# A change to a kernel

A Trainium2 kernel in raw Bass. Each change is traced through the code before it is run; then its result is given, and at the end why.

## The inputs

The reference program's inputs, by name, type and shape:

~~~text
L0_attn_hidden_states: float32 [1, 2048, 256]
L0_attn_w_qkv: float32 [768, 256]
L0_attn_w_o: float32 [256, 256]
L0_ffn_Wg: float32 [16, 256]
L0_ffn_balance_bias: float32 [16]
L0_ffn_W1: float32 [16, 256, 128]
L0_ffn_W2: float32 [16, 128, 256]
L1_attn_W: float32 [256, 768]
L1_attn_b: float32 [768]
L1_ffn_w_router: float32 [256, 16]
L1_ffn_we1: float32 [16, 256, 128]
L1_ffn_we3: float32 [16, 256, 128]
L1_ffn_we2: float32 [16, 128, 256]
L1_ffn_ws1: float32 [256, 512]
L1_ffn_ws3: float32 [256, 512]
L1_ffn_ws2: float32 [512, 256]
~~~

## The kernel

This version passes the check below. Parts that the changes do not touch are left out, as marked.

~~~python
from contextlib import ExitStack
import concourse.bass as bass
from concourse import mybir
ALU = mybir.AluOpType
ACT = mybir.ActivationFunctionType
F32 = mybir.dt.float32
BF16 = mybir.dt.bfloat16
I32 = mybir.dt.int32
U32 = mybir.dt.uint32
AX_X = mybir.AxisListType.X
P = 128
S = 2048
D = 256
T = S // P
KH = D // P
CH = 512
C = S // CH
TC = CH // P
# ... lines 19 to 22 left out
E = 16
HID = 128
HS = 512
TOP0, TOP1 = 2, 4
# ... lines 27 to 32 stand in the diff
PARTS = 3
Q_PART = [0, 0, 0, 1, 1, 2]
# ... lines 35 to 39 left out
class Steps:
    def __init__(self, eng, sem):
        self.eng, self.sem, self.n = eng, sem, 0
    def __call__(self, instruction):
        instruction.then_inc(self.sem, 1)
        self.n += 1
    def sync(self):
        self.eng.wait_ge(self.sem, self.n)
    def then(self, instruction):
        self(instruction)
        self.sync()
class Memory:
    def __init__(self, nc, ctx):
        self.nc, self.ctx = nc, ctx
    def sb(self, name, shape, dt=F32):
        return self.ctx.enter_context(self.nc.sbuf_tensor(name, shape, dt))
    def ps(self, name, shape, dt=F32):
        return self.ctx.enter_context(self.nc.psum_tensor(name, shape, dt))
    def sem(self, name):
        return self.ctx.enter_context(self.nc.semaphore(name))
    def scratch(self, name, shape, dt=F32):
        return self.nc.dram_tensor(name, shape, dt, kind="Internal").ap()
# ... lines 62 to 74 left out
def norm_stats(dve, step, x, stat, c, std_wanted):
    tiles = range(c * TC, (c + 1) * TC)
# ... lines 77 to 82 left out
    dve.tensor_scalar(stat["var"][:, c * TC:(c + 1) * TC], stat["mv"][:, c * TC:(c + 1) * TC, 1], EPS, None,
                      ALU.add).then_inc(std_wanted, 1)
# ... lines 85 to 89 left out
def route(dve, step, r, scores, top, tiles, eps, factor, masks_ready, ranks_ready, ranks, slots_ready, ranks_read=None):
# ... lines 91 to 125 left out
    count, before, total, rank = r["count"], r["before"], r["total"], r["ps_rank"]
# ... lines 127 to 155 left out
    step.then(dve.tensor_tensor(count[:, :, :], rank.rearrange("p (i e) -> p e i", e=E),
                                before[:, :, :], ALU.add))
    yield
    for k in range(top):
        step.then(dve.tensor_tensor(r["any"][:, :, :], r["hot"][:, k, :, :],
# ... lines 161 to 167 stand in the diff
    yield
    step.then(dve.tensor_reduce(r["tilef"][:, 0:tiles], r["ended"][:, 0:tiles, :], AX_X, ALU.add))
    yield
    step.then(dve.tensor_scalar(r["tilef"][:, 0:tiles], r["tilef"][:, 0:tiles], float(E - 1), None, ALU.min))
    yield
    dve.tensor_copy(r["tile_e"][:, EPAD:EPAD + tiles], r["tilef"][:, 0:tiles]).then_inc(slots_ready, 1)
# ... lines 174 to 178 left out
PB = 4
def load_keys(eng, m, g, tokens, done):
    for t in range(TERMS):
        src = m.qk_parts[K_PART[t], D + g * HG * HD:D + (g + 1) * HG * HD, tokens]
        eng.dma_start(m.ks[g % 2][t * HD:(t + 1) * HD, :, tokens], src.rearrange("(h d) t -> d h t", d=HD)).then_inc(done, 16)
def load_queries(eng, m, g, c, done):
    for t in range(TERMS):
        src = m.qk_parts[Q_PART[t], g * HG * HD:(g + 1) * HG * HD, c * CH:(c + 1) * CH]
        eng.dma_start(m.qs[c][t * HD:(t + 1) * HD, :, :], src.rearrange("(h d) t -> d h t", d=HD)).then_inc(done, 16)
def load_first_group(eng, m, c):
    for n in range(4 * c, 4 * c + 4):
        eng.wait_ge(m.parts_out[n], 16)
    load_keys(eng, m, 0, slice(c * CH, (c + 1) * CH), m.first_in[c])
    load_queries(eng, m, 0, c, m.first_in[c])
CLEAR = 16
# ... lines 194 to 203 stand in the diff
    m.ident16 = m.sb("ident16", [P, P], BF16)
    m.ones_f = m.sb("ones_f", [P, P])
# ... lines 206 to 216 left out
    m.r = {
# ... lines 218 to 221 left out
        "total_i": m.sb("total_i", [P, E], I32), "end": m.sb("end", [P, E]),
        "slotf": m.sb("slotf", [P, TOP1, T]), "slot": m.sb("slot", [P, TOP1, T], U32),
        "ended": masks[0:1, :, :, :].rearrange("p k i e -> p (k i e)")[:, 0:NT1 * E].rearrange("p (t e) -> p t e", e=E),
        "tilef": m.sb("tilef", [1, NT1]), "tile_e": m.sb("tile_e", [1, EPAD + NT1 + 3 * EPAD], I32),
        "iota_e": m.iota_f[:, 0:E].unsqueeze(1), "iota_t": m.iota_f, "ones_e": m.ones_f[:, 0:E],
# ... lines 227 to 235 stand in the diff
FIRST_ROWS = 10
LOAD_AHEAD = 4
ROW_COST, TURN_COST, EXP_COST = 0.1, 1.0, 0.2
def attention_plan():
# ... lines 240 to 254 left out
    for n, pair in enumerate(pairs):
# ... lines 256 to 274 left out
    plan, done, debt = [], 0, 0.0
# ... lines 276 to 298 left out
    for slot in range(NT0 + 3):
# ... lines 300 to 316 left out
def stage_first(nc, m, a):
# ... lines 318 to 324 left out
    with ExitStack() as ctx:
        l = Memory(nc, ctx)
        qs, ks = m.qs, m.ks
        NPB = 6
# ... lines 329 to 333 left out
        XB = 4
        xs = l.sb("moe0_xs", [P, XB, D])
# ... lines 336 to 340 left out
        ys = l.sb("moe0_ys", [P, XB, D])
        yg = l.sb("moe0_yg", [P, 2, TOP0, D])
        ps_st = [l.ps(f"ps_st{b}", [P, 2, CH]) for b in range(2)]
        NSM = 3
        ps_row = [l.ps(f"ps_row{b}", [P, CH]) for b in range(NSM)]
        ps_o = l.ps("ps_o", [P, CH])
# ... lines 347 to 351 left out
        xt = m.xt
        xn, stat = m.xn, m.stat
        split = probs[:, NPB // 2:NPB, :, :].rearrange("p b h t -> p (b h t)").bitcast(BF16).rearrange(
            "p (b r t) -> p b r t", b=PB, r=PARTS)
        ps_t = [ps_row[b][:, 0:D].rearrange("p (k t) -> p k t", k=KH) for b in range(2)]
# ... lines 357 to 362 left out
        x_first = [l.sem(f"a_x_in{c}") for c in range(C)]
# ... lines 364 to 371 left out
        masks_ready, slots_ready = l.sem("a_masks_ready"), l.sem("a_slots_ready")
        consts, consts16, zero_ready = l.sem("a_consts"), l.sem("a_consts16"), l.sem("a_zero_ready")
        k_in = [l.sem(f"b_k_in{b}") for b in range(2)]
        q_in = [l.sem(f"b_q_in{c}") for c in range(C)]
# ... lines 376 to 380 left out
        step_sem, pool_sem = l.sem("b_dve"), l.sem("b_pool")
        dispatched = l.sem("b_dispatched")
        x_in = [l.sem(f"moe0_x_in{b}") for b in range(XB)]
        y_out = [l.sem(f"moe0_y_out{b}") for b in range(XB)]
        h_used, hid_ready = l.sem("moe0_h_used"), l.sem("moe0_hid_ready")
        masked = l.sem("b_masked")
        gathered = [l.sem(f"moe0_gathered{b}") for b in range(2)]
        summed = l.sem("moe0_summed")
# ... lines 389 to 396 left out
        def _(sp):
# ... lines 398 to 402 left out
            for c in range(C):
                sp.dma_start(m.x[:, c * TC:(c + 1) * TC, :],
                             a["x"][0, c * CH:(c + 1) * CH, :].rearrange("(i p) d -> p i d", p=P)).then_inc(x_first[c], 16)
            sp.wait_ge(consts16, 1)
            sp.dma_start(ks[0][KROWS:MROWS, :, :].rearrange("r h (j t) -> r (h j) t", t=P),
                         m.ones16[0:PARTS, :].unsqueeze(1).to_broadcast([PARTS, HG * T, P])).then_inc(ones_in[0], 16)
            for n in range(4 * C):
                c, o = n // 4, n % 4
                sp.wait_ge(low_ready, n + 1)
                sp.dma_start(m.qk_parts[:, o * P:(o + 1) * P, c * CH:(c + 1) * CH].rearrange("r p t -> p r t"),
                             split[:, n % PB, :, :]).then_inc(m.parts_out[n], 16)
                if c > 0 and o == 1:
                    load_first_group(sp, m, c - 1)
                if n == 4 * C - 3:
                    rows_out(0, 0)
            load_first_group(sp, m, C - 1)
            sp.wait_ge(qk_done, 4 * C)
            sp.dma_start(ks[1][KROWS:MROWS, :, :].rearrange("r h (j t) -> r (h j) t", t=P),
                         m.ones16[0:PARTS, :].unsqueeze(1).to_broadcast([PARTS, HG * T, P])).then_inc(ones_in[1], 16)
# ... lines 422 to 445 left out
        def _(pool):
            step = Steps(pool, pool_sem)
# ... lines 448 to 452 left out
            step(pool.affine_select(out=m.ident[:, :], in_=m.ident[:, :], compare_op=ALU.not_equal, fill=1.0,
                                    base=0, pattern=[[-1, P]], channel_multiplier=1))
            step(pool.iota(m.iota_i[:, 0:P], [[1, P]], base=0, channel_multiplier=0))
            pool.wait_ge(zero_ready, 1)
            step(pool.affine_select(out=m.before_f[:, :], in_=m.ones_f[:, :], compare_op=ALU.is_gt, fill=0.0,
                                    base=0, pattern=[[1, P]], channel_multiplier=-1))
            step(pool.affine_select(out=m.within[:, :].rearrange("p (e i) -> p e i", i=T),
                                    in_=m.ones_f[:, 0:1].unsqueeze(2).to_broadcast([P, E, T]),
                                    compare_op=ALU.is_gt, fill=0.0, base=0, pattern=[[0, E], [1, T]],
                                    channel_multiplier=0))
# ... lines 463 to 481 left out
            for u in plan:
                if u[0] == "exp":
# ... lines 484 to 498 left out
                    if k >= TC * c:
# ... lines 500 to 502 left out
                        pool.affine_select(out=corner, in_=corner, compare_op=ALU.is_ge, fill=keep, base=0,
                                           pattern=[[0, 2], [1, P]], channel_multiplier=-1).then_inc(masked, 1)
# ... lines 505 to 507 left out
                elif u[0] == "h":
# ... lines 509 to 513 left out
                    pool.tensor_tensor(hid[:, j % 2, :], h_tanh[:, j % 2, :], h_copy[:, j % 2, :],
                                       ALU.mult).then_inc(hid_ready, 1)
                elif u[0] == "y":
                    j = u[1]
                    pool.wait_ge(row_used, used(row_of["y", j]))
                    pool.dma_start(m.yd0[j * P:(j + 1) * P, :], ys[:, j % XB, :]).then_inc(y_out[j % XB], 16)
                elif u[0] == "fetch":
                    i = u[1]
                    if i == 0:
                        for b in range(XB):
                            pool.wait_ge(y_out[b], 16 * len(range(b, NT0, XB)))
                    if i >= 2:
                        pool.wait_ge(summed, (i - 1) * TOP0)
                    for k in range(TOP0):
                        pool.indirect_dma_start(out=yg[:, i % 2, k, :], out_offset=None, in_=m.yd0,
                                                in_offset=bass.IndirectOffsetOnAxis(m.r["slot"][:, k, i:i + 1], 0)
                                                ).then_inc(gathered[i % 2], 16)
        @block.scalar
        def _(act):
            def copy_output(at):
                g, c = exps[at][1:3]
                act.wait_ge(pv_done, (at + 1) // 2)
                act.copy(m.o_t[:, g, c * CH:(c + 1) * CH], ps_o[:, :]).then_inc(o_copied, 1)
# ... lines 537 to 540 left out
            act.dma_start(bias, a["balance_bias"].unsqueeze(0).to_broadcast([P, E])).then_inc(b_in, 16)
# ... lines 542 to 545 left out
            def turned_tokens(c):
                for i in range(c * TC, (c + 1) * TC):
                    act.wait_ge(t_done, i + 1)
                    act.copy(xt[:, :, i * P:(i + 1) * P], ps_t[i % 2]).then_inc(xt_ready, 1)
            def values_and_gate(c):
                for i in range(c * TC, (c + 1) * TC):
                    act.wait_ge(v_done, i + 1)
                    act.copy(m.v_all[:, i, :, 0:HD], ps_v[i % 2][:, 0:D].rearrange("p (h d) -> p h d", d=HD))
                    act.copy(scores[:, i, :], ps_v[i % 2][:, D:D + E]).then_inc(v_copied, 1)
            def high_and_mid(n):
                act.wait_ge(qk_done, n + 1)
                if n >= PB:
                    act.wait_ge(m.parts_out[n - PB], 16)
                act.copy(split[:, n % PB, 0, :], ps_qk[n % 2]).then_inc(high_ready, 1)
                act.wait_ge(rest_ready, n + 1)
                act.copy(split[:, n % PB, 1, :], rest[:, n % 2, :]).then_inc(mid_ready, 1)
            root(0)
            turned_tokens(0)
# ... lines 564 to 586 left out
            for u in plan:
                if u[0] == "exp":
                    g, c, k = u[1:4]
                    off = max(0, k - TC * c) * P
                    if at == NPB // 2:
                        for n in range(4 * C - PB, 4 * C):
                            act.wait_ge(m.parts_out[n], 16)
                    act.wait_ge(st_done, at + 1)
                    if at >= NPB:
                        act.wait_ge(pv_done, (at - NPB) // 2 + 1)
                    act.activation(probs[:, at % NPB, :, off:CH], ps_st[at % 2][:, :, off:CH], ACT.Exp,
                                   scale=HD ** -0.5).then_inc(exp_done, 1)
# ... lines 599 to 601 left out
                elif u[0] == "h":
                    j = u[1]
                    act.wait_ge(row_done, row_of["h", j] + 1)
                    if j >= 2:
                        act.wait_ge(hid_ready, j - 1)
                    bank = ps_row[row_of["h", j] % NSM]
                    act.activation(h_tanh[:, j % 2, :], bank[:, 0:HID], ACT.Tanh, scale=0.5)
                    act.copy(h_copy[:, j % 2, :], bank[:, 0:HID]).then_inc(h_used, 1)
            copy_output(len(exps) - 1)
        @block.vector
        def _(dve):
            step = Steps(dve, step_sem)
            turned, reduced, n = 0, 0, -1
            def rest_of(n):
# ... lines 616 to 618 left out
                dve.tensor_tensor(rest[:, n % 2, :], ps_qk[n % 2], split[:, n % PB, 0, :],
                                  ALU.subtract).then_inc(rest_ready, 1)
# ... lines 621 to 628 left out
            def before_plan():
# ... lines 630 to 648 left out
                dve.tensor_tensor(scores[:, :, :], scores[:, :, :], bias.unsqueeze(1).to_broadcast([P, T, E]),
                                  ALU.add).then_inc(logit_ready, 1)
# ... lines 651 to 671 left out
            for u in plan:
# ... lines 673 to 693 left out
                bank = ps_row[n % NSM]
# ... lines 695 to 733 left out
        def _(pe):
# ... lines 735 to 821 left out
            for u in plan:
# ... lines 823 to 828 left out
                if u[0] == "exp":
                    g, c, k, pair = u[1:]
# ... lines 831 to 853 left out
                bank = ps_row[n % NSM]
                if u[0] == "max":
# ... lines 856 to 858 left out
                    for at, (h, i, j, w) in enumerate(pieces):
                        cols = bank[:, at * w:(at + 1) * w]
# ... lines 861 to 873 left out
                elif u[0] == "x":
# ... lines 875 to 883 left out
                    pe.wait_ge(x_in[j % XB], 16 * (j // XB + 1))
# ... lines 885 to 893 left out
                elif u[0] == "g":
                    j = u[1]
                    bank_free(n)
                    pe.wait_ge(hid_ready, j + 1)
# ... lines 898 to 908 left out
def rolled(eng, lag, tiles, unroll, tick, ahead=lambda j: None):
    start = -(-(lag + 2) // unroll) * unroll
    stop = start + (tiles - start) // unroll * unroll
    for j in range(start):
        if j % unroll == 0:
            ahead(j)
        tick(j, j % unroll)
    with eng.Fori(start, stop, unroll) as j:
        ahead(j)
        for u in range(unroll):
            tick(j + u, u)
    for j in range(stop, tiles + lag):
        if j % unroll == 0:
            ahead(j)
        tick(j, j % unroll)
# ... lines 924 to 937 stand in the diff
        hid_t = l.sb("moe1_hid_t", [P, 2, P])
        ys = l.sb("moe1_ys", [P, U, D])
        yg = l.sb("moe1_yg", [P, YG, top, D])
        ps_x = [l.ps(f"moe1_ps_x{b}", [P, KH, P]) for b in range(2)]
        ps_h = [l.ps(f"moe1_ps_h{b}", [P, W1]) for b in range(2)]
        ps_g = [l.ps(f"moe1_ps_g{b}", [P, P]) for b in range(2)]
# ... lines 944 to 956 stand in the diff
            return not isinstance(j, int) or 0 <= j < tiles
        def since(j, n):
            return not isinstance(j, int) or j >= n
        @block.sync
        def _(sp):
            def tick(j, u):
# ... lines 963 to 974 stand in the diff
                             m.x[:, i:i + OUT, :]).then_inc(stored, 16)
            sp.wait_ge(stored, 16 * T // OUT)
        @block.scalar
        def _(act):
            def tick(j, u):
                if there(j):
# ... lines 981 to 984 left out
                    act.copy(xs_t[:, b, :, :], ps_x[b][:, :, :]).then_inc(x_copied, 1)
                j = j - 1
                if there(j):
                    b = (u - 1) % 2
                    act.wait_ge(h_done, j + 1)
                    if since(j, 2):
# ... lines 991 to 1001 stand in the diff
                    dve.wait_ge(act_done, j)
                    if since(j - 1, 2):
                        dve.wait_ge(g_turned, j - 2)
                    dve.tensor_tensor(hid[:, b, :], ps_h[b][:, HID:2 * HID], act_out[:, b, :],
                                      ALU.mult).then_inc(hid_ready, 1)
                if there(j - 2):
# ... lines 1008 to 1011 left out
                    dve.tensor_copy(hid_t[:, b, :], ps_g[b][:, :]).then_inc(g_copied, 1)
                if there(j - 3):
                    b = (u - 3) % 2
                    dve.wait_ge(y_done, j - 2)
                    to = (u - 3) % U
                    if since(j - 3, U):
                        dve.wait_ge(y_out[to], (j - 3 - to) * (16 // U))
# ... lines 1019 to 1044 stand in the diff
            experts = []
            def load_experts(j):
                experts[:] = nc.values_load_multi_w_load_instructions(
                    m.r["tile_e"][0:1, bass.ds(j + (EPAD - U), U + BODY)], engines=[mybir.EngineType.PE], min_val=0,
                    max_val=E - 1, skip_runtime_bounds_check_because=IN_RANGE)[1]
            def tick(j, u):
                if there(j):
                    b = u % 2
                    pe.wait_ge(x_in[u % U], (j - u % U) * (16 // U) + 16)
# ... lines 1054 to 1058 left out
                if there(j - 1):
# ... lines 1060 to 1062 left out
                    if since(j - 1, 2):
                        pe.wait_ge(hid_ready, j - 2)
# ... lines 1065 to 1068 left out
                if there(j - 2):
                    b = u % 2
                    pe.wait_ge(hid_ready, j - 1)
                    if since(j - 2, 2):
                        pe.wait_ge(g_copied, j - 3)
                    pe.transpose(ps_g[b][:, :], hid[:, b, :], m.ident[:, :]).then_inc(g_turned, 1)
                if there(j - 3):
                    b = (u - 3) % 2
                    e = experts[U + u - 3]
                    pe.wait_ge(g_copied, j - 2)
                    if since(j - 3, 2):
                        pe.wait_ge(y_copied, j - 4)
# ... lines 1081 to 1105 stand in the diff
        ws3 = l.sb("ws3", [P, KH, HS])
        bias = l.sb("bias_qkv", [P, 3 * D])
        scores = l.sb("scores2", [P, T, E])
        peak = l.sb("peak", [P, T])
        gram = l.sb("gram", [P, KH, DP])
# ... lines 1111 to 1115 left out
        t1, t2 = l.sb("t1", [P, 2 * D]), l.sb("t2", [P, D])
        bq = m.bq
# ... lines 1118 to 1125 stand in the diff
        rec = l.sb("rec", [P, 2, NH])
# ... lines 1127 to 1145 stand in the diff
        square_ready, root_ready = l.sem("e_square_ready"), l.sem("e_root_ready")
        a_done, gate_ready, b_done, hid_ready = l.sem("e_a_done"), l.sem("e_gate_ready"), l.sem("e_b_done"), l.sem("e_hid_ready")
        ab = [ps_ab, ps_t]
        r["ps_rank"], r["ps_count"] = ps_o[:, 0, :], ps_o[:, 1, :]
        block = ctx.enter_context(nc.Block())
        units = [(c, s) for c in range(C) for s in range(HS // P)]
        @block.sync
        def _(sp):
# ... lines 1154 to 1156 left out
            sp.dma_start(bias[:, :], a["b_attn"].unsqueeze(0).to_broadcast([P, 3 * D])).then_inc(b_in, 16)
            sp.dma_start(ws1[:, :, :], a["ws1"].rearrange("(k p) o -> p k o", p=P)).then_inc(s_in, 16)
            sp.dma_start(ws3[:, :, :], a["ws3"].rearrange("(k p) o -> p k o", p=P)).then_inc(s_in, 16)
            sp.dma_start(m.ws2[:, :, :], a["ws2"].rearrange("(k p) o -> p k o", p=P)).then_inc(m.tail_in, 16)
            sp.dma_start(m.w13[:, :, :, :], a["we13"].rearrange("(k p) (e h) -> p k e h", p=P, e=E)).then_inc(m.moe1_w_in, 16)
# ... lines 1162 to 1175 stand in the diff
                act.wait_ge(std_wanted, c + 1)
                act.activation(stat["std"][:, c * TC:(c + 1) * TC], stat["var"][:, c * TC:(c + 1) * TC],
                               ACT.Sqrt).then_inc(std_ready, 1)
            def copy_turned(c, tiles):
                for i in tiles:
                    i += c * TC
                    act.wait_ge(t_done, i + 1)
                    act.copy(xt[:, :, i * P:(i + 1) * P],
                             ps_t[i % 2][:, 0:D].rearrange("p (k t) -> p k t", k=KH)).then_inc(xt_ready, 1)
            for i in range(T + 1):
                if i < T:
# ... lines 1187 to 1189 left out
                    act.copy(heads_t[:, i % 2, :, :], ps_back[i % 2]).then_inc(back_copied, 1)
# ... lines 1191 to 1197 left out
            copy_turned(C - 1, range(TC))
            act.wait_ge(logit_ready, 1)
# ... lines 1200 to 1206 stand in the diff
                    act.activation(root[:, :], square[:, :], ACT.Sqrt).then_inc(root_ready, 1)
                act.wait_ge(a_done, n + 1)
                if n >= 2:
                    act.wait_ge(hid_ready, n - 1)
                act.activation(gate[:, n % 2, :], ab[n % 2][0][:, :], ACT.Silu).then_inc(gate_ready, 1)
        @block.vector
        def _(dve):
            step = Steps(dve, step_sem)
            def normalize(i):
# ... lines 1216 to 1222 left out
                dve.tensor_tensor(heads[:, i % 2, :, :], by_head[:, :, 0:HD],
                                  rec[:, i % 2, :].unsqueeze(2).to_broadcast([P, NH, HD]),
                                  ALU.mult).then_inc(heads_ready, 1)
            for i in range(T + 2):
                if i < T:
                    normalize(i)
                if i >= 2:
                    dve.wait_ge(w_done, i - 1)
                    dve.tensor_tensor(m.x[:, i - 2, :], ps_w, m.x[:, i - 2, :], ALU.add).then_inc(added, 1)
# ... lines 1232 to 1234 left out
                    if (i - 1) % TC == 0:
                        cs = slice(i - 1 - TC, i - 1)
                        dve.tensor_scalar(stat["var"][:, cs], stat["mv"][:, cs, 1], EPS, None,
                                          ALU.add).then_inc(std_wanted, 1)
# ... lines 1239 to 1253 left out
            step.then(dve.tensor_reduce(peak[:, :], ps_l[:, :, :], AX_X, ALU.max))
            dve.tensor_tensor(scores[:, :, :], ps_l[:, :, :], peak[:, :].unsqueeze(2).to_broadcast([P, T, E]),
                              ALU.subtract).then_inc(logit_ready, 1)
            dve.wait_ge(exp_ready, 1)
            step.then(dve.tensor_reduce(peak[:, :], scores[:, :, :], AX_X, ALU.add))
# ... lines 1259 to 1264 stand in the diff
            def gated(n):
                c, s = units[n]
                dve.wait_ge(gate_ready, n + 1)
                dve.wait_ge(b_done, n + 1)
                dve.tensor_tensor(hid[:, s, c * CH:(c + 1) * CH], ab[n % 2][1][:, :], gate[:, n % 2, :],
                                  ALU.mult).then_inc(hid_ready, 1)
            for n in range(BEFORE_NORMS):
                gated(n)
            dve.wait_ge(gram_copied, KH)
            for k in range(KH):
                dve.tensor_copy(sums[:, k, :], gram[:, k, D:DP].to_broadcast([P, P])).then_inc(gram_copied, 1)
# ... lines 1276 to 1287 left out
            dve.tensor_tensor(square[:, :], ps_ab[0][:, :], t1[:, :], ALU.add).then_inc(square_ready, 1)
# ... lines 1289 to 1292 left out
            dve.tensor_tensor(kv[:, :], ps_o[:, 0, :], kv[:, :], ALU.add).then_inc(norms_read, 1)
# ... lines 1294 to 1302 left out
            step.then(dve.tensor_tensor(t2[:, :], t2[:, :], t1[:, 0:D], ALU.mult))
            step.then(dve.tensor_tensor(kv[:, :], kv[:, :], t2[:, :], ALU.mult))
            step(dve.tensor_tensor(bq[:, :], bias[:, 0:D], kv[:, :], ALU.mult))
            step.then(dve.tensor_scalar(t2[:, :], kv[:, :], float(TOP1 + 1), None, ALU.mult))
            step(dve.tensor_tensor(wq[:, :, :], w[:, :, 0:D], t2[:, :].unsqueeze(1).to_broadcast([P, KH, D]), ALU.mult))
# ... lines 1308 to 1313 stand in the diff
                pe.wait_ge(xn_ready, c + 1)
                for i in range(c * TC, (c + 1) * TC):
# ... lines 1316 to 1357 left out
                            pe.wait_ge(ones_ready, 1)
                        turn_and_score(j // TC - 1)
# ... lines 1360 to 1366 stand in the diff
            mm.then_inc(gram_done, 1)
            pe.wait_ge(s_in, 32)
            def shared(n):
                c, s = units[n]
# ... lines 1371 to 1376 left out
                if n >= 2:
                    pe.wait_ge(hid_ready, n - 1)
# ... lines 1379 to 1384 left out
            pe.wait_ge(hid_ready, BEFORE_NORMS)
            pe.wait_ge(gram_copied, 2 * KH)
# ... lines 1387 to 1393 left out
            pe.wait_ge(slots_ready, 1)
# ... lines 1395 to 1403 left out
            shared(BEFORE_NORMS)
            pe.wait_ge(norms_read, 1)
# ... lines 1406 to 1411 stand in the diff
        common(nc, m)
        m.cleared = [m.sem(f"cleared{layer}") for layer in range(2)]
        m.o_t = m.sb("o_t", [P, NG, S])
        with ExitStack() as attention:
            l = Memory(nc, attention)
            m.xn = m.o_t[:, NG // 2:NG, :].rearrange("p g (i d) -> p (g i) d", d=D)
            m.v_all = l.sb("v_all", [P, T, NH, HD + 1])
            m.qs = [l.sb(f"qs{c}", [MROWS, HG, CH], BF16) for c in range(C)]
            m.ks = [l.sb("ks0", [MROWS, HG, S], BF16)]
            m.xt = l.sb("xt_ks1", [P, KH, S])
            m.ks.append(m.xt[0:MROWS, :, :].rearrange("p k s -> p (k s)").bitcast(BF16).rearrange(
# ... lines 1423 to 1429 stand in the diff
            m.moe0_w_in = l.sem("moe0_w_in")
            stage_first(nc, m, a)
        m.xt2 = m.sb("xt2", [P, KH, S])
        m.hid_s = m.o_t
        m.bq = m.sb("bq", [P, D])
        m.w13 = m.sb("w13", [P, KH, E, 2 * HID])
        m.we2 = m.sb("we2", [P, E, D])
        m.ws2 = m.sb("ws2", [P, HS // P, D])
        m.wq = m.sb("wq", [P, KH, D])
        m.tail_in, m.moe1_w_in = m.sem("tail_in"), m.sem("moe1_w_in")
        stage_second(nc, m, a)
        stage_experts(nc, m, out)
def kernel(L0_attn_hidden_states, L0_attn_w_qkv, L0_attn_w_o, L0_ffn_Wg, L0_ffn_balance_bias, L0_ffn_W1, L0_ffn_W2,
           L1_attn_W, L1_attn_b, L1_ffn_w_router, L1_ffn_we1, L1_ffn_we3, L1_ffn_we2, L1_ffn_ws1, L1_ffn_ws3,
# ... lines 1444 to 1464 left out
~~~

## The check

Each version is built for the chip and then run in the instruction-level simulator with its race detector on. The run must end, and the outputs must be finite and agree with the reference within bounds. A version can fail by a data race, a semaphore race, a deadlock, NaN or inf, wrong values, a read of memory that it has not written, or a refusal by the build. The simulator fills memory that was never written with NaN and refuses most reads of bytes that still belong to an earlier tile.

## Change 1, to the kernel above

~~~diff
--- before.py
+++ after.py
@@ -27,6 +27,8 @@
 NT0 = S * TOP0 // P + E - 1
 NT1 = S * TOP1 // P + E - 1
 EPAD = 8
+XW = D + 2
+YRING = 4
 IN_RANGE = "the routing counts from zero and takes the minimum with E - 1"
 EPS = 1e-5
 NEG = -1e30
@@ -161,7 +163,14 @@
                                     count[:, :, :].rearrange("p e i -> p i e"), ALU.mult))
         yield
         step.then(dve.tensor_reduce(r["slotf"][:, k, :], r["any"][:, :, :], AX_X, ALU.add))
-        dve.tensor_copy(r["slot"][:, k, :], r["slotf"][:, k, :]).then_inc(slots_ready, 1)
+        if "home" not in r:
+            dve.tensor_copy(r["slot"][:, k, :], r["slotf"][:, k, :]).then_inc(slots_ready, 1)
+        else:
+            step.then(dve.tensor_copy(r["slot"][:, k, :], r["slotf"][:, k, :]))
+            step.then(dve.tensor_scalar(r["place"][:, k, :], r["slot"][:, k, :].bitcast(I32), YRING * P - 1, None,
+                                        ALU.bitwise_and))
+            dve.tensor_tensor(r["place"][:, k, :], r["home"][:, k, :], r["place"][:, k, :],
+                              ALU.subtract).then_inc(slots_ready, 1)
         yield
     step.then(dve.tensor_tensor(r["ended"][:, 0:tiles, :], r["end"][0:1, :].unsqueeze(1).to_broadcast([1, tiles, E]),
                                 r["iota_t"][0:1, 0:tiles].unsqueeze(2).to_broadcast([1, tiles, E]), ALU.is_le))
@@ -194,10 +203,11 @@
 HEAD = 11
 TURNED = 16
 def clear(eng, m, buf, first, last, done):
+    width = buf.shape[1]
     for at in range(first, last, CLEAR):
         n = min(CLEAR, last - at)
         eng.dma_start(buf.rearrange("(j p) d -> p j d", p=P)[:, at:at + n, :],
-                      m.zeros[:, :].unsqueeze(1).to_broadcast([P, n, D])).then_inc(done, 16)
+                      m.zeros[:, 0:width].unsqueeze(1).to_broadcast([P, n, width])).then_inc(done, 16)
 def common(nc, m):
     m.x = m.sb("x_res", [P, T, D])
     m.ident = m.sb("ident", [P, P])
@@ -227,9 +237,9 @@
         "within": m.within, "before16": m.before16, "ones16": m.ones16,
     }
     m.xd0 = m.scratch("xd0", [NT0 * P, D])
-    m.xd1 = m.scratch("xd1", [NT1 * P, D])
+    m.xd1 = m.scratch("xd1", [NT1 * P, XW])
     m.yd0 = m.scratch("yd0", [NT0 * P, D])
-    m.yd1 = m.scratch("yd1", [NT1 * P, D])
+    m.yd1 = m.scratch("yd1", [S * TOP1 + YRING * P, D])
     m.qk_parts = m.scratch("qk_parts", [PARTS, 2 * D, S], BF16)
 TURN_AHEAD = 5
 RANKS_AT = 18
@@ -924,14 +934,16 @@
 def stage_experts(nc, m, out):
     tiles, top, xd, yd = NT1, TOP1, m.xd1, m.yd1
     W1 = 2 * HID
-    YG = 4
+    YG = 8
     OUT = 2
-    U = 4
+    U = YRING
     BODY = 16
     with ExitStack() as ctx:
         l = Memory(nc, ctx)
         w1, w2 = m.w13, m.we2
-        xs = l.sb("moe1_xs", [P, U, D])
+        xs = l.sb("moe1_xs", [P, U, XW])
+        ring = l.sb("moe1_ring", [P, U], I32)
+        home = l.sb("moe1_home", [P, tiles], I32)
         xs_t = l.sb("moe1_xs_t", [P, 2, KH, P])
         act_out = l.sb("moe1_act", [P, 2, HID])
         hid = l.sb("moe1_hid", [P, 2, HID])
@@ -944,13 +956,14 @@
         ps_y = [l.ps(f"moe1_ps_y{b}", [P, D]) for b in range(2)]
         x_in = [l.sem(f"moe1_x_in{b}") for b in range(U)]
         y_out = [l.sem(f"moe1_y_out{b}") for b in range(U)]
-        gathered = [l.sem(f"moe1_gathered{b}") for b in range(YG)]
+        fetched = [l.sem(f"moe1_fetched{b}") for b in range(YG)]
+        pool_sem, home_ready = l.sem("moe1_pool"), l.sem("moe1_home_ready")
         x_turned, x_copied = l.sem("moe1_x_turned"), l.sem("moe1_x_copied")
         h_done, act_done, hid_ready = l.sem("moe1_h_done"), l.sem("moe1_act_done"), l.sem("moe1_hid_ready")
         g_turned, g_copied = l.sem("moe1_g_turned"), l.sem("moe1_g_copied")
         y_done, y_copied = l.sem("moe1_y_done"), l.sem("moe1_y_copied")
         summed = l.sem("moe1_summed")
-        tail_done, tail_added, bias_added = l.sem("tail_done"), l.sem("tail_added"), l.sem("bias_added")
+        tail_done, tail_added = l.sem("tail_done"), l.sem("tail_added")
         stored = l.sem("stored")
         block = ctx.enter_context(nc.Block())
         def there(j):
@@ -963,12 +976,9 @@
                 if there(j):
                     if since(j, U):
                         sp.wait_ge(x_turned, j - (U - 1))
+                        sp.wait_ge(home_ready, j - (U - 1))
                     sp.dma_start(xs[:, u % U, :], xd[bass.ds(j * P, P), :]).then_inc(x_in[u % U], 16)
-                k = j - 2 * U
-                if there(k):
-                    sp.wait_ge(y_copied, k + 1)
-                    sp.dma_start(yd[bass.ds(k * P, P), :], ys[:, u % U, :]).then_inc(y_out[u % U], 16)
-            rolled(sp, 2 * U, tiles, BODY, tick)
+            rolled(sp, 0, tiles, BODY, tick)
             for i in range(0, T, OUT):
                 sp.wait_ge(summed, (i + OUT) * top)
                 sp.dma_start(out[0, i * P:(i + OUT) * P, :].rearrange("(i p) d -> p i d", p=P),
@@ -991,11 +1001,16 @@
                         act.wait_ge(hid_ready, j - 1)
                     act.activation(act_out[:, b, :], ps_h[b][:, 0:HID], ACT.Silu).then_inc(act_done, 1)
             rolled(act, 1, tiles, BODY, tick)
+            for b in range(U):
+                act.wait_ge(y_out[b], 16 * len(range(b, tiles, U)))
+            for i in range(T):
+                if i >= YG:
+                    act.wait_ge(summed, (i - YG + 1) * top)
+                act.dma_start(yg[:, i % YG, :, :],
+                              yd[i * top * P:(i + 1) * top * P, :].rearrange("(k p) d -> p k d", p=P)
+                              ).then_inc(fetched[i % YG], 16)
         @block.vector
         def _(dve):
-            dve.tensor_tensor(m.x[:, :, :], m.x[:, :, :], m.bq[:, :].unsqueeze(1).to_broadcast([P, T, D]),
-                              ALU.add).then_inc(bias_added, 1)
-            dve.wait_ge(bias_added, 1)
             def tick(j, u):
                 if there(j - 1):
                     b = (u - 1) % 2
@@ -1019,26 +1034,32 @@
                     dve.tensor_copy(ys[:, to, :], ps_y[b][:, :]).then_inc(y_copied, 1)
             rolled(dve, 3, tiles, BODY, tick)
             for i in range(T):
-                dve.wait_ge(tail_done, i + 1)
-                dve.scalar_tensor_tensor(m.x[:, i, :], ps_h[i % 2][:, 0:D], 1.0 / (TOP1 + 1), m.x[:, i, :],
-                                         ALU.mult, ALU.add).then_inc(tail_added, 1)
-                dve.wait_ge(tail_added, i + 1)
-                dve.wait_ge(gathered[i % YG], 16 * top * (i // YG + 1))
+                t = i - TAIL_FIRST
+                if t >= 0:
+                    dve.wait_ge(tail_done, t + 1)
+                    dve.scalar_tensor_tensor(m.x[:, i, :], ps_h[t % 2][:, 0:D], 1.0 / (TOP1 + 1), m.x[:, i, :],
+                                             ALU.mult, ALU.add).then_inc(tail_added, 1)
+                    dve.wait_ge(tail_added, t + 1)
+                dve.wait_ge(fetched[i % YG], 16 * (i // YG + 1))
                 for k in range(top):
                     dve.scalar_tensor_tensor(m.x[:, i, :], yg[:, i % YG, k, :], m.r["weight"][:, i, k:k + 1],
                                              m.x[:, i, :], ALU.mult, ALU.add).then_inc(summed, 1)
                     dve.wait_ge(summed, i * top + k + 1)
         @block.gpsimd
         def _(pool):
-            for b in range(U):
-                pool.wait_ge(y_out[b], 16 * len(range(b, tiles, U)))
-            for i in range(T):
-                if i >= YG:
-                    pool.wait_ge(summed, (i - YG + 1) * top)
-                for k in range(top):
-                    pool.indirect_dma_start(out=yg[:, i % YG, k, :], out_offset=None, in_=yd,
-                                            in_offset=bass.IndirectOffsetOnAxis(m.r["slot"][:, k, i:i + 1], 0)
-                                            ).then_inc(gathered[i % YG], 16)
+            step = Steps(pool, pool_sem)
+            step.then(pool.iota(ring[:, :], [[P, U]], base=S * top, channel_multiplier=1))
+            for j in range(tiles + 3):
+                if j < tiles:
+                    pool.wait_ge(x_in[j % U], 16 * (j // U + 1))
+                    pool.tensor_tensor(home[:, j:j + 1], xs[:, j % U, D + 1:XW].bitcast(I32), ring[:, j % U:j % U + 1],
+                                       ALU.add).then_inc(home_ready, 1)
+                k = j - 3
+                if k >= 0:
+                    pool.wait_ge(home_ready, k + 1)
+                    pool.wait_ge(y_copied, k + 1)
+                    pool.indirect_dma_start(out=yd, out_offset=bass.IndirectOffsetOnAxis(home[:, k:k + 1].bitcast(U32), 0),
+                                            in_=ys[:, k % U, :], in_offset=None).then_inc(y_out[k % U], 16)
         @block.tensor
         def _(pe):
             pe.wait_ge(m.moe1_w_in, 32)
@@ -1081,25 +1102,28 @@
                     pe.matmul(ps_y[b][:, :], hid_t[:, b, :], w2[:, bass.ds(e, 1), :],
                               start=True, stop=True).then_inc(y_done, 1)
             rolled(pe, 3, tiles, BODY, tick, load_experts)
-            pe.wait_ge(m.tail_in, 16)
             pe.wait_ge(hid_ready, tiles)
-            for i in range(T):
-                if i >= 2:
-                    pe.wait_ge(tail_added, i - 1)
+            for i in range(TAIL_FIRST, T):
+                t = i - TAIL_FIRST
+                if t >= 2:
+                    pe.wait_ge(tail_added, t - 1)
                 for s in range(HS // P):
-                    pe.matmul(ps_h[i % 2][:, 0:D], m.hid_s[:, s, i * P:(i + 1) * P], m.ws2[:, s, :],
+                    pe.matmul(ps_h[t % 2][:, 0:D], m.hid_s[:, s, i * P:(i + 1) * P], m.ws2[:, s, :],
                               start=(s == 0), stop=False)
                 for k in range(KH):
-                    mm = pe.matmul(ps_h[i % 2][:, 0:D], m.xt2[:, k, i * P:(i + 1) * P], m.wq[:, k, :],
+                    mm = pe.matmul(ps_h[t % 2][:, 0:D], m.xt2[:, k, i * P:(i + 1) * P], m.wq[:, k, :],
                                    start=False, stop=(k == KH - 1))
                 mm.then_inc(tail_done, 1)
+TAIL_FIRST = 10
 BEFORE_NORMS = 13
 GRAM_FIRST = 8
 def stage_second(nc, m, a):
     with ExitStack() as ctx:
         l = Memory(nc, ctx)
         DP = D + 1
-        xn = l.sb("xn2", [P, T, DP])
+        xn = l.sb("xn2", [P, T, XW])
+        home = l.sb("home", [P, TOP1, T], I32)
+        place = l.sb("place", [P, TOP1, T], I32)
         w = l.sb("w_attn", [P, KH, 3 * D])
         wr = l.sb("w_router", [P, KH, E])
         ws1 = l.sb("ws1", [P, KH, HS])
@@ -1118,8 +1142,10 @@
         gate = l.sb("gate", [P, 2, CH])
         xt, hid, wq = m.xt2, m.hid_s, m.wq
         ps_t = [l.ps(f"ps_t2{b}", [P, CH]) for b in range(2)]
-        ps_g = [l.ps(f"ps_gram{b}", [P, DP]) for b in range(KH)]
-        ps_l = l.ps("ps_l2", [P, T, E])
+        banks_g = [l.ps(f"ps_gram{b}", [P, CH]) for b in range(KH)]
+        ps_g = [b[:, 0:DP] for b in banks_g]
+        bank_l = l.ps("ps_l2", [P, CH])
+        ps_l = bank_l[:, 0:T * E].rearrange("p (i e) -> p i e", e=E)
         ps_ab = [l.ps(f"ps_ab{b}", [P, CH]) for b in range(2)]
         ps_o = l.ps("ps_o2", [P, 2, D])
         wo = l.sb("wo", [P, KH, D])
@@ -1127,19 +1153,23 @@
         heads = l.sb("heads", [P, 2, NH, HD])
         heads_t = l.sb("heads_t", [P, 2, KH, P])
         ps_turn = [b[:, :].rearrange("p (g t) -> p g t", g=NG) for b in ps_ab]
-        ps_back = [b[:, 0:D].rearrange("p (k t) -> p k t", k=KH) for b in ps_g]
+        ps_back = [b[:, 0:D].rearrange("p (k t) -> p k t", k=KH) for b in banks_g]
+        ps_tail = [*banks_g, bank_l, ps_o[:, :, :].rearrange("p i d -> p (i d)"), *ps_t, *ps_ab][0:TAIL_FIRST // 2]
         ps_w = ps_o[:, 0, :]
         wo_in, turned, rec_ready = l.sem("c_wo_in"), l.sem("c_turned"), l.sem("c_rec_ready")
         heads_ready, back, back_copied = l.sem("c_heads_ready"), l.sem("c_back"), l.sem("c_back_copied")
         w_done, added = l.sem("c_w_done"), l.sem("c_added")
         stat, r = m.stat, dict(m.r)
+        r["home"], r["place"] = home, place
+        home_ready, pool_sem = l.sem("e_home_ready"), l.sem("e_pool")
+        tail_done, tail_added = l.sem("e_tail_done"), l.sem("e_tail_added")
         w_in, b_in, s_in = l.sem("e_w_in"), l.sem("e_b_in"), l.sem("e_s_in")
         std_wanted, std_ready, step_sem = l.sem("e_std_wanted"), l.sem("e_std_ready"), l.sem("e_dve")
         ones_ready = l.sem("e_ones_ready")
         xn_ready, t_done, xt_ready, l_done = l.sem("e_xn_ready"), l.sem("e_t_done"), l.sem("e_xt_ready"), l.sem("e_l_done")
         logit_ready, exp_ready = l.sem("e_logit_ready"), l.sem("e_exp_ready")
         masks_ready, ranks_ready, slots_ready = l.sem("e_masks_ready"), l.sem("e_ranks_ready"), l.sem("e_slots_ready")
-        dispatched = l.sem("e_dispatched")
+        dispatched = [l.sem(f"e_dispatched{half}") for half in range(2)]
         gram_done, gram_copied = l.sem("e_gram_done"), l.sem("e_gram_copied")
         gw_done, prod_ready, norms_done = l.sem("e_gw_done"), l.sem("e_prod_ready"), l.sem("e_norms_done")
         norms_read = l.sem("e_norms_read")
@@ -1162,14 +1192,23 @@
             sp.dma_start(m.we2[:, :, :], a["we2"].rearrange("e p d -> p e d")).then_inc(m.moe1_w_in, 16)
         @block.gpsimd
         def _(pool):
+            step = Steps(pool, pool_sem)
             pool.memset(xn[:, :, D:DP], 1.0).then_inc(ones_ready, 1)
+            pool.iota(home[:, :, :], [[P, TOP1], [TOP1 * P, T]], base=-S * TOP1, channel_multiplier=1).then_inc(home_ready, 1)
             pool.wait_ge(m.cleared[1], 16 * -(-NT1 // CLEAR))
             for k in range(TOP1):
                 pool.wait_ge(slots_ready, k + 1)
-                for i in range(T):
-                    pool.indirect_dma_start(out=m.xd1, out_offset=bass.IndirectOffsetOnAxis(r["slot"][:, k, i:i + 1], 0),
-                                            in_=xn[:, i, 0:D], in_offset=None).then_inc(dispatched, 16)
-            pool.wait_ge(dispatched, 16 * TOP1 * T)
+                for half in range(2):
+                    tiles = slice(half * T // 2, (half + 1) * T // 2)
+                    if k:
+                        pool.wait_ge(dispatched[half], 16 * k * T // 2)
+                    step.then(pool.tensor_copy(xn[:, tiles, DP:XW].bitcast(I32), place[:, k, tiles].unsqueeze(2)))
+                    for i in range(T)[tiles]:
+                        pool.indirect_dma_start(out=m.xd1, in_=xn[:, i, :], in_offset=None,
+                                                out_offset=bass.IndirectOffsetOnAxis(r["slot"][:, k, i:i + 1], 0)
+                                                ).then_inc(dispatched[half], 16)
+            for half in range(2):
+                pool.wait_ge(dispatched[half], 16 * TOP1 * T // 2)
         @block.scalar
         def _(act):
             def root_of(c):
@@ -1200,7 +1239,7 @@
             act.activation(scores[:, :, :], scores[:, :, :], ACT.Exp).then_inc(exp_ready, 1)
             act.wait_ge(gram_done, 1)
             for k in range(KH):
-                act.copy(gram[:, k, :], ps_g[k][:, :]).then_inc(gram_copied, 1)
+                act.copy(gram[:, k, :], ps_g[k]).then_inc(gram_copied, 1)
             for n in range(len(units)):
                 if n == BEFORE_NORMS:
                     act.wait_ge(square_ready, 1)
@@ -1259,6 +1298,7 @@
             step.then(dve.reciprocal(peak[:, :], peak[:, :]))
             step.then(dve.tensor_tensor(scores[:, :, :], scores[:, :, :],
                                         peak[:, :].unsqueeze(2).to_broadcast([P, T, E]), ALU.mult))
+            dve.wait_ge(home_ready, 1)
             for _ in route(dve, step, r, scores, TOP1, NT1, 0.0, TOP1 / (TOP1 + 1), masks_ready, ranks_ready, 1,
                            slots_ready):
                 pass
@@ -1308,6 +1348,14 @@
             step.sync()
             for n in range(BEFORE_NORMS, len(units)):
                 gated(n)
+            step.then(dve.tensor_tensor(m.x[:, :, :], m.x[:, :, :], bq[:, :].unsqueeze(1).to_broadcast([P, T, D]),
+                                        ALU.add))
+            for b, bank in enumerate(ps_tail):
+                dve.wait_ge(tail_done, b + 1)
+                pair = m.x[:, 2 * b:2 * b + 2, :]
+                step(dve.scalar_tensor_tensor(pair, bank[:, :].rearrange("p (i d) -> p i d", d=D), 1.0 / (TOP1 + 1), pair,
+                                              ALU.mult, ALU.add))
+            step.sync()
         @block.tensor
         def _(pe):
             def turn_and_score(c):
@@ -1360,7 +1408,7 @@
             turn_and_score(C - 1)
             for i in range(T):
                 for k in range(KH):
-                    mm = pe.matmul(ps_g[k][:, :], xn[:, i, k * P:(k + 1) * P], xn[:, i, :],
+                    mm = pe.matmul(ps_g[k], xn[:, i, k * P:(k + 1) * P], xn[:, i, 0:DP],
                                    start=(i == 0), stop=(i == T - 1))
                 if i == GRAM_FIRST:
                     route_ranks(pe, r, masks_ready).then_inc(ranks_ready, 1)
@@ -1406,6 +1454,16 @@
             pe.wait_ge(square_ready, 1)
             for n in range(BEFORE_NORMS + 1, len(units)):
                 shared(n)
+            pe.wait_ge(m.tail_in, 16)
+            pe.wait_ge(hid_ready, len(units))
+            for b, bank in enumerate(ps_tail):
+                for i in (2 * b, 2 * b + 1):
+                    cols = bank[:, i % 2 * D:(i % 2 + 1) * D]
+                    for s in range(HS // P):
+                        pe.matmul(cols, m.hid_s[:, s, i * P:(i + 1) * P], m.ws2[:, s, :], start=(s == 0), stop=False)
+                    for k in range(KH):
+                        mm = pe.matmul(cols, xt[:, k, i * P:(i + 1) * P], wq[:, k, :], start=False, stop=(k == KH - 1))
+                mm.then_inc(tail_done, 1)
 def two_layers(nc, a, out):
     with ExitStack() as ctx:
         m = Memory(nc, ctx)
@@ -1423,7 +1481,7 @@
                 "p (h s) -> p h s", h=HG))
             m.w1 = l.sb("moe0_w1", [P, KH, E, HID])
             m.w2 = l.sb("moe0_w2", [P, E, D])
-            m.zeros = l.sb("zeros", [P, D])
+            m.zeros = l.sb("zeros", [P, XW])
             m.zero16 = l.sb("zero16", [P, P], BF16)
             m.parts_out = [l.sem(f"parts_out{n}") for n in range(4 * C)]
             m.first_in = [l.sem(f"first_in{c}") for c in range(C)]
~~~

### Trace

1. The hunks, in order.
- Constants `XW = 258`, `YRING = 4`.
- `route`: `slot` now feeds `place`, and `slots_ready` moves to the `place` subtraction when `"home"` is in `r`.
- `clear` takes its width from `buf`; `xd1` becomes 258 wide and `yd1` becomes 8192 + 512 rows.
- `stage_experts`: YG 8, `xs` wider, new `ring` and `home`, `fetched` for `gathered`; SP drops the stores, ACT gets plain fetches, DVE and PE start the tail at tile 10, Pool scatters `ys`.
- `stage_second`: `xn` wider, `home`, `place`, full-bank PSUM names, `ps_tail`, split `dispatched`, five tail banks on PE and DVE, the bias add moved in.
- `zeros` becomes 258 wide.

2. Index arithmetic. The iota gives `home[p,k,i] = 128k + 512i + p - 8192`. `place` is that minus `slot & 511`. With slot = 128j + q, `slot & 511` is 128(j%4) + q. In the experts stage `ring[q,u] = 8192 + 128u + q`, and row q of tile j arrives in slot u = j%4. The sum is 512i + 128k + p. For i=15, k=3, p=127 that is 8191. An empty row has place 0 and goes to 8192 + 128u + q, at most 8703, and `yd1` has 8704 rows. All magnitudes stay below 2^24, so the fp32 subtract on VectorE is exact; the Trainium skill's GPSIMD page gives an exact add when all three operands are one 32-bit integer type, as here.

3. Is `place` read too soon? `slot` is written under `step.then`, the mask under `step.then`, and the subtract carries `slots_ready`. `dve.wait_ge(home_ready, 1)` precedes `route`, which covers the iota. Pool's `wait_ge(slots_ready, k + 1)` covers both `slot` and `place`.

4. The scatter now reads `xn[:, i, :]`, so column 256 as well. It was written by `pool.memset(xn[:, :, D:DP], 1.0)` with `ones_ready`, and Pool itself does not wait for that. PE does: `pe.wait_ge(ones_ready, 1)` precedes a `turn_and_score`; the last score precedes DVE's softmax, and routing follows, so `slots_ready` comes after the memset. Columns 0:256 come through the same chain.

5. Column 257 is rewritten per k. At k=0 no DMA has read it. At k=1, half 0 waits `16*1*16//2 = 128`, which is eight DMAs of 16, all issued so far for that half. At k=3 the wait is 384, again all. `step.then` holds the DMAs until the copy ends. The two halves count separate semaphores, so neither can fill the other's count. The final wait is 512 each. PE's gram reads `xn[:, i, 0:DP]`, which leaves column 257 out.

6. Is the fp32 view of `place` dangerous? The values are negative, so their bits read as an fp32 NaN. The column is only copied by DMA with fp32 on both sides, then read through `bitcast(I32)`. Printed matmuls stop at column 257 exclusive. The transposes of `xs` are in lines 1054-1058, left out; `ps_x` has KH x 128 columns, which matches 0:256. Whether a finite test looks at bytes moved by a DMA is not shown. This stays a residual risk.

7. Clears: NT1 = 64 + 15 = 79, five DMAs, 80 counts, equal to the unchanged wait. The fill line of `zeros` is left out.

8. SP loop: `rolled(sp, 0, 79, 16, tick)` gives start 16, stop 64, then 64..78. At j=4 it waits `x_turned` 1 and `home_ready` 1, both readers of slot 0. At j=78 it waits 75 for each, tile 74, the slot's former tile. Both readers of `xs` are covered.

9. Pool loop and a possible cycle. At j=10 Pool waits x_in[2] >= 48; SP issued that load after home_ready 7, given at Pool's j=6. Then k=7 waits `y_copied` 8. PE reaches y of tile 7 in tick 10, which needs x_in of tile 10, already asked for. DVE's copy of tile 7 waits `y_out[3] >= 16`, tile 3's scatter, which Pool issued at its j=6. No cycle. At the end j=81 sends k=78; PE and DVE run to tick 81.

10. Two scatters into the same dump row? Only tiles with equal j%4 share one. Tile k's scatter waits for `y_copied` k+1, and DVE made that copy only after `y_out[k%4] >= 16*(k//4)`, hence after tile k-4 landed. Real rows are unique. `ys` reuse has the same closure. `wait_ge(home_ready, k + 1)` orders the index column before descriptor generation.

11. Fetches: ACT waits each `y_out[b]` for 16 x 20 (19 for b=3), 79 tiles in all. Then `yg[:, i % 8]` for i=8 waits `summed` 4, tile 0 finished. DVE waits `fetched[0] >= 32` at i=8, and only one fetch per slot is in flight. The `(k p)` view matches row 512i + 128k + p.

12. Tail in stage two. `ps_tail` is g0, g1, l, o, t0: eight full-bank tensors printed, 8 x 2 KiB. PE waits `hid_ready` 16. Odd units read `ps_t[0]` in ACT's Silu, and `gated` follows that; the gram banks passed `gram_copied`, `ps_l` passed routing, `ps_o` passed `norms_read`. `wq` is written before `step.sync()`, which precedes units 13 to 15, so `hid_ready` 16 also covers `wq`. `tail_in` covers `ws2`.

13. Does the second group's `start` hurt the first in one bank? The Trainium skill's PSUM page says `first_mm` clears bits, not data, and the first group is already complete. DVE waits `tail_done` b+1, after both halves, and PE is by then in another bank. The bias add on `m.x` uses `step.then`; the pairs are disjoint, and `step.sync()` ends them.

14. Tail in experts: tiles 10..15, t=0..5. DVE at i=10 waits `tail_done` 1; PE at t=2 waits `tail_added` 1. PE first waits `hid_ready` 79, so `ps_h` is drained. Tiles 0..9 received bias and tail earlier, and each tile gets them once.

15. Operands: the Pool work touches SBUF only; the `scalar_tensor_tensor` has one PSUM input. Experts-stage SBUF: `yg` goes to 32 KiB, beside about 119 KiB of persistent printed weights and activations and some 13 KiB of other buffers; that is well short of the roughly 208 KiB usable, though some lines are left out.

16. Weighing. Every new handoff examined has a closing wait. The riskiest new access is the overlapping scatter of `ys` into `yd1`, dump rows included, closed by DVE's `y_out` wait before each `y_copied`. What remains is the NaN-shaped integer column and unseen lines. The forecast is a pass.

Verdict before the run: it passes the check (chance of passing: 70 in 100).

### Result

The version produced NaN or inf.

~~~text
NonfiniteError: xn2 has 128 nan elements, 0.3875968992248062%
~~~

## Trying a fix

Step 6 found it: `place` is always negative, hence NaN as fp32. In each dispatch of `xn[:, i, :]`, 128 of 128 x 258 elements are column 257, the message's 0.3876%. Dump rows should move to the front of `yd1`, making every carried integer positive.

~~~diff
--- before.py
+++ after.py
@@ -1008,5 +1008,5 @@
                     act.wait_ge(summed, (i - YG + 1) * top)
                 act.dma_start(yg[:, i % YG, :, :],
-                              yd[i * top * P:(i + 1) * top * P, :].rearrange("(k p) d -> p k d", p=P)
+                              yd[U * P + i * top * P:U * P + (i + 1) * top * P, :].rearrange("(k p) d -> p k d", p=P)
                               ).then_inc(fetched[i % YG], 16)
         @block.vector
@@ -1049,5 +1049,5 @@
         def _(pool):
             step = Steps(pool, pool_sem)
-            step.then(pool.iota(ring[:, :], [[P, U]], base=S * top, channel_multiplier=1))
+            step.then(pool.iota(ring[:, :], [[P, U]], base=0, channel_multiplier=1))
             for j in range(tiles + 3):
                 if j < tiles:
@@ -1195,5 +1195,5 @@
             step = Steps(pool, pool_sem)
             pool.memset(xn[:, :, D:DP], 1.0).then_inc(ones_ready, 1)
-            pool.iota(home[:, :, :], [[P, TOP1], [TOP1 * P, T]], base=-S * TOP1, channel_multiplier=1).then_inc(home_ready, 1)
+            pool.iota(home[:, :, :], [[P, TOP1], [TOP1 * P, T]], base=YRING * P, channel_multiplier=1).then_inc(home_ready, 1)
             pool.wait_ge(m.cleared[1], 16 * -(-NT1 // CLEAR))
             for k in range(TOP1):
~~~

`place` now lies in 1..8703, finite subnormals as fp32. Adding `ring`, 0..511, gives 512 + 512i + 128k + p, at most 8703, inside the 8704 rows, and the fetch adds the same 512. Empty rows carry 0 and reach rows 0..511. Waits and sizes stay as they were. The risk is an unrelated fault in the experts stage or the tail, which the early stop may have hidden. Chance of passing: 84 in 100.

The patched version stopped with an error in the simulator.

~~~text
RuntimeError: Attempt to update semaphore #183 tail_done but uncleared and last updated by moe0_summed
~~~

### A second try, on top of the first

The NaN fault is gone; a fault that it hid now shows. `tail_done` holds semaphore #183, last updated by the first stage's `moe0_summed` and never cleared. The semaphores not used before ran out. After the first stage, 2 (`tail_in`, `moe1_w_in`), 42 in `stage_second` and 28 in `stage_experts` precede `tail_done`: 72, as many as 184 to 255. So `tail_done`, `tail_added` and `stored` are over, likely also `summed` if a left-out line declares one after `moe0_summed`. The change added ten net. A repair has to save four: `e_tail_added` has no printed user; `e_pool` can signal the `home` iota; `moe1_home_ready` can count the `ring` iota, shifting its waits by one; and the experts tail can continue the count of `y_done`, which PE alone raises.

~~~diff
--- before.py
+++ after.py
@@ -958,5 +958,5 @@
         y_out = [l.sem(f"moe1_y_out{b}") for b in range(U)]
         fetched = [l.sem(f"moe1_fetched{b}") for b in range(YG)]
-        pool_sem, home_ready = l.sem("moe1_pool"), l.sem("moe1_home_ready")
+        home_ready = l.sem("moe1_home_ready")
         x_turned, x_copied = l.sem("moe1_x_turned"), l.sem("moe1_x_copied")
         h_done, act_done, hid_ready = l.sem("moe1_h_done"), l.sem("moe1_act_done"), l.sem("moe1_hid_ready")
@@ -964,5 +964,5 @@
         y_done, y_copied = l.sem("moe1_y_done"), l.sem("moe1_y_copied")
         summed = l.sem("moe1_summed")
-        tail_done, tail_added = l.sem("tail_done"), l.sem("tail_added")
+        tail_added = l.sem("tail_added")
         stored = l.sem("stored")
         block = ctx.enter_context(nc.Block())
@@ -977,5 +977,5 @@
                     if since(j, U):
                         sp.wait_ge(x_turned, j - (U - 1))
-                        sp.wait_ge(home_ready, j - (U - 1))
+                        sp.wait_ge(home_ready, j - (U - 2))
                     sp.dma_start(xs[:, u % U, :], xd[bass.ds(j * P, P), :]).then_inc(x_in[u % U], 16)
             rolled(sp, 0, tiles, BODY, tick)
@@ -1037,5 +1037,5 @@
                 t = i - TAIL_FIRST
                 if t >= 0:
-                    dve.wait_ge(tail_done, t + 1)
+                    dve.wait_ge(y_done, tiles + t + 1)
                     dve.scalar_tensor_tensor(m.x[:, i, :], ps_h[t % 2][:, 0:D], 1.0 / (TOP1 + 1), m.x[:, i, :],
                                              ALU.mult, ALU.add).then_inc(tail_added, 1)
@@ -1048,5 +1048,5 @@
         @block.gpsimd
         def _(pool):
-            step = Steps(pool, pool_sem)
+            step = Steps(pool, home_ready)
             step.then(pool.iota(ring[:, :], [[P, U]], base=0, channel_multiplier=1))
             for j in range(tiles + 3):
@@ -1057,5 +1057,5 @@
                 k = j - 3
                 if k >= 0:
-                    pool.wait_ge(home_ready, k + 1)
+                    pool.wait_ge(home_ready, k + 2)
                     pool.wait_ge(y_copied, k + 1)
                     pool.indirect_dma_start(out=yd, out_offset=bass.IndirectOffsetOnAxis(home[:, k:k + 1].bitcast(U32), 0),
@@ -1114,5 +1114,5 @@
                     mm = pe.matmul(ps_h[t % 2][:, 0:D], m.xt2[:, k, i * P:(i + 1) * P], m.wq[:, k, :],
                                    start=False, stop=(k == KH - 1))
-                mm.then_inc(tail_done, 1)
+                mm.then_inc(y_done, 1)
 TAIL_FIRST = 10
 BEFORE_NORMS = 13
@@ -1162,6 +1162,6 @@
         stat, r = m.stat, dict(m.r)
         r["home"], r["place"] = home, place
-        home_ready, pool_sem = l.sem("e_home_ready"), l.sem("e_pool")
-        tail_done, tail_added = l.sem("e_tail_done"), l.sem("e_tail_added")
+        pool_sem = l.sem("e_pool")
+        tail_done = l.sem("e_tail_done")
         w_in, b_in, s_in = l.sem("e_w_in"), l.sem("e_b_in"), l.sem("e_s_in")
         std_wanted, std_ready, step_sem = l.sem("e_std_wanted"), l.sem("e_std_ready"), l.sem("e_dve")
@@ -1195,5 +1195,5 @@
             step = Steps(pool, pool_sem)
             pool.memset(xn[:, :, D:DP], 1.0).then_inc(ones_ready, 1)
-            pool.iota(home[:, :, :], [[P, TOP1], [TOP1 * P, T]], base=YRING * P, channel_multiplier=1).then_inc(home_ready, 1)
+            step(pool.iota(home[:, :, :], [[P, TOP1], [TOP1 * P, T]], base=YRING * P, channel_multiplier=1))
             pool.wait_ge(m.cleared[1], 16 * -(-NT1 // CLEAR))
             for k in range(TOP1):
@@ -1299,5 +1299,5 @@
             step.then(dve.tensor_tensor(scores[:, :, :], scores[:, :, :],
                                         peak[:, :].unsqueeze(2).to_broadcast([P, T, E]), ALU.mult))
-            dve.wait_ge(home_ready, 1)
+            dve.wait_ge(pool_sem, 1)
             for _ in route(dve, step, r, scores, TOP1, NT1, 0.0, TOP1 / (TOP1 + 1), masks_ready, ranks_ready, 1,
                            slots_ready):
~~~

Four fewer semaphores cover the three known to be over and one possible more. Later `e_pool` increments follow `slots_ready`, so they follow DVE's wait. SP's first `home_ready` wait becomes 2, the iota and tile 0. The tail's `y_done` counts run from 80 to 85, raised by PE in program order. The risks are a left-out use of a removed name, a miscounted wait, and a fault later in the tail or fetches. Chance of passing: 82 in 100.

The patched version passed the check.

The pass confirms both repairs together; the patched version was not run on a chip. The new bases change only how rows are encoded and where they lie, which satisfies the float check. The semaphore savings cure a real reuse, and no wait is lost; the names given up are folded into existing counts, but for `e_tail_added`, which had no printed user. The fourth saving rested on a guess at a left-out line, and no run shows whether three would do.

## Why change 1 failed

The first rule comes from the first message: the simulator tests an operand for finiteness by its dtype, whatever the words mean to their reader. Before the change the dispatch took only `xn[:, i, 0:D]`, real floats. On a chip the bits would likely pass unchanged: the Trainium skill's DMA page describes a default copy as memcpy and a cast only between differing dtypes, both sides here are F32, and Pool reads the word back as int32. The new bases therefore likely quiet the check only, and mend nothing that a chip would meet.

The second rule comes from the second message: a semaphore taken over from an ended stage must be back at zero before it is raised again, since a leftover count can satisfy a new wait. The Trainium skill's overview gives 256 semaphores per NeuronCore. After the first stage the printed lines asked for 65 before the change, 75 with it and 71 in the patched version. At 65 the kernel stayed within the 72 that the second try counted as unused; at 75 it did not.

The trace in hindsight. Step 6 reached the first cause and dropped it. It stated that the values "are negative, so their bits read as an fp32 NaN", then closed with "Whether a finite test looks at bytes moved by a DMA is not shown". The check lists "NaN or inf" as a failure of its own, beside the demand that the outputs be finite, so the doubt leaned toward a failure. Step 16 then kept it as a remainder and ranked the `yd1` scatter higher.

Step 2 had the arithmetic that makes the NaN certain on every schedule: no value of the column reaches zero. Step 6's reading that the printed matmuls leave the column out is right but does not help, because the DMA itself is a float read.

The second fault has no step at all. Step 1 lists `fetched` for `gathered` and the split `dispatched`, and step 15 adds up SBUF, but semaphores were never added up. The change adds eleven declarations and takes one away from the printed stages. That sum would have raised the question of how many were left, though the first stage's left-out lines keep the total from being counted in full.

To carry over. When integers ride in a column of a float tile, work out their bit patterns over the whole range: small negative int32 values are fp32 NaN and fail a finiteness check at the first DMA that reads them as floats, while small positive ones are finite subnormals. Add up semaphores as well as bytes: a change that declares more of them can run into ones that an earlier stage left uncleared.
